# A change to a kernel

A Trainium2 kernel in raw Bass. Each change is traced through the code before it is run; then its result is given, and at the end why.

## The inputs

The reference program's inputs, by name, type and shape:

~~~text
x: float32 [12500, 64]
src: int32 [212500]
dst: int32 [212500]
edge_attr_32: float32 [212500, 32]
edge_type_200: int32 [212500]
L0_gnn_r: float32 [200, 64]
L0_gnn_W: float32 [64, 64]
L1_gnn_W1: float32 [64, 160]
L1_gnn_b1: float32 [64]
L1_gnn_W2: float32 [64, 64]
L1_gnn_b2: float32 [64]
L1_gnn_w_ih: float32 [192, 64]
L1_gnn_w_hh: float32 [192, 64]
L1_gnn_b_ih: float32 [192]
L1_gnn_b_hh: float32 [192]
L2_gnn_W1: float32 [64, 128]
L2_gnn_b1: float32 [128]
L2_gnn_W2: float32 [128, 64]
L2_gnn_b2: float32 [64]
L2_gnn_eps: float32 [1]
L3_gnn_W_l: float32 [64, 64]
L3_gnn_b_l: float32 [64]
L3_gnn_W_r: float32 [64, 64]
~~~

## The kernel

This version passes the check below. Parts that the changes do not touch are left out, as marked.

~~~python
from contextlib import ExitStack
import concourse.bass as bass
from concourse import mybir
ALU = mybir.AluOpType
ACT = mybir.ActivationFunctionType
AX_X = mybir.AxisListType.X
F32 = mybir.dt.float32
BF16 = mybir.dt.bfloat16
I32 = mybir.dt.int32
P = 128
N_NODES = 12500
N_EDGES = 212500
F = 64
# ... lines 14 to 16 left out
NP = J * P
# ... lines 18 to 22 left out
K = 8
ST = K * P
SUPERS = -(-N_EDGES // ST)
# ... lines 26 to 31 left out
ROW = F + 1
SHARE = 4
SHARE_LOG = 2
GT = 4
SPAN_GROUPS = GT * P
SPAN_ROWS = SHARE * SPAN_GROUPS
SPANS = -(-(-(-(EP + (SHARE - 1) * JU * P) // SPAN_ROWS)) // 4) * 4
# ... lines 39 to 42 left out
PACK = 2 * P
W = 80
# ... lines 45 to 47 left out
RING = 4
TURNS = SUPERS // RING
# ... lines 50 to 56 left out
def need(eng, sem, value):
    if not (isinstance(value, int) and value <= 0):
        eng.wait_ge(sem, value)
def first_then_loop(eng, n):
    yield 0
    with eng.Fori(1, n) as i:
        yield i
def first_loop_last(eng, n):
    yield 0
    with eng.Fori(1, n - 1) as i:
        yield i
    yield n - 1
def tiles_of(s):
    return LAST_TILES if isinstance(s, int) and s == SUPERS - 1 else K
def gnn_kernel(nc, x_in, src_steps, src_rows, src_cols, dst_cols, edge_t, w0bd, w1ab, w1c, w2x, wihx, whx,
               w21, b21, w22, b22, eps_in, wl3, wr3b, out):
    with ExitStack() as ctx:
        def sb(c, name, shape, dt=F32):
            return c.enter_context(nc.sbuf_tensor(name, shape, dt))
        def psum(c, name, shape, dt=F32):
            return c.enter_context(nc.psum_tensor(name, shape, dt))
        def lasting_sem(name):
            return ctx.enter_context(nc.semaphore(name))
        stage_sems = []
        def sem(name):
            stage_sems.append(nc.alloc_semaphore(name=name))
            return stage_sems[-1]
# ... lines 84 to 87 left out
        u_tab = nc.dram_tensor("u_tab", [NP, F], F32).ap()
        dinv_tab = nc.dram_tensor("dinv_tab", [J, P], F32).ap()
# ... lines 90 to 111 left out
        iotab = sb(ctx, "iotab", [P, P], BF16)
        pidx = sb(ctx, "pidx", [P, 1])
        at_row = sb(ctx, "at_row", [P, 2])
        minus_pidx = sb(ctx, "minus_pidx", [P, 1])
        zero_t = sb(ctx, "zero_t", [P, P])
# ... lines 117 to 128 left out
        def hold(eng, semaphore, value):
            if not (isinstance(value, int) and value <= 0):
                eng.wait_ge(semaphore, value)
                eng.sem_inc(passed, 1)
# ... lines 133 to 190 left out
        with ExitStack() as ph:
# ... lines 192 to 251 left out
            with nc.Block() as block:
# ... lines 253 to 298 left out
                def _(act):
# ... lines 300 to 307 left out
                    nc.scalar.activation(w2x_sb[0:F, F + 1:F + 2], w2x_sb[0:F, F:F + 1], ACT.Copy,
                                         scale=-1.0).then_inc(b2_negated, 1)
# ... lines 310 to 316 left out
                    for j in range(J):
                        nc.scalar.activation(h_nm[:, j, :], x_nm[:, j, :], ACT.Identity,
                                             bias=stat[:, 1, j:j + 1]).then_inc(x_centered, 1)
# ... lines 320 to 327 left out
                    nc.scalar.activation(stat[:, 3, :], stat[:, 2, :], ACT.Sqrt, scale=1.0 / F,
                                         bias=eps_c[:, 0:1]).then_inc(x_rooted, 1)
                    act.wait_ge(rstd_ready, 1)
                    for j in range(J):
                        nc.scalar.activation(h_nm[:, j, :], h_nm[:, j, :], ACT.Relu,
                                             scale=stat[:, 4, j:j + 1]).then_inc(x_scaled, 1)
# ... lines 334 to 338 left out
                def _(dve):
# ... lines 340 to 346 left out
                    def codes(tiles):
                        step(dve.tensor_scalar(code_i[:, 0, tiles], cols_i[:, 0, tiles], P - 1, None, ALU.bitwise_and))
                        step(dve.tensor_scalar(code_i[:, 1, tiles], cols_i[:, 0, tiles], 7, None, ALU.arith_shift_right))
                        settled()
                        dve.tensor_copy(src_lo[:, tiles], code_i[:, 0, tiles]).then_inc(his_coded, 1)
                        dve.tensor_copy(hi_b[:, tiles], code_i[:, 1, tiles]).then_inc(his_coded, 1)
                        settled()
                    def one_hots(low, high):
# ... lines 355 to 465 left out
                def _(pe):
                    def count(low, high):
# ... lines 468 to 479 left out
                    pe.matmul(ps_deg[:, 0:J], identb[:, :], zero_b[:, 0:J], start=True, stop=False,
                              skip_group_check=True)
# ... lines 482 to 506 left out
        def window_parts_of(s, eng, table=meta):
            word = eng.value_load(table[0:1, bass.ds(s, 1)], min_val=0, max_val=BASE_MAX * PACK + PACK - 1)
            return word // PACK, word % PACK
        def window_parts(i, b, eng, table=meta):
            return window_parts_of(2 * i + b, eng, table)
        def before(eng, s):
            return eng.value_load(cumx[0:1, bass.ds(s, 1)], min_val=0, max_val=SUPERS * PACK)
        def further(eng, base, w):
            return nc.s_assert_within(base + (w + 1) * W, 0, BASE_MAX, skip_runtime_bounds_check_because=
                                      "windows end with the one that holds the greatest destination")
        end_stage()
        with ExitStack() as ph:
            rel = sb(ph, "rel", [P, 2, K])
            relb = sb(ph, "relb", [P, 2, K], BF16)
# ... lines 521 to 528 stand in the diff
            one_lo = sb(ph, "one_lo0", [P, 2, K, P], BF16)
            one_hi = sb(ph, "one_hi0", [P, 2, K, JU], BF16)
            dup = sb(ph, "dup", [P, 2, K, P], BF16)
            next_at = sb(ph, "next_at", [P, 2, JU])
            picked = sb(ph, "picked", [P, 2, K // 2, JU])
            at_f = sb(ph, "at_f", [P, 2, K // 2])
            row_at = sb(ph, "row_at", [P, RING, K], I32)
            msg = sb(ph, "msg", [P, RING, K, ROW])
            ps_dst = psum(ph, "ps_dst", [P, K, P])
            ps_msg = psum(ph, "ps_msg", [P, 2, K, F])
# ... lines 539 to 550 stand in the diff
                                         "at_summed", "at_ready", "cleared"))
            CODED = K + 2
            with nc.Block() as block:
                @block.sync
                def _(sp):
                    dinv_of = dinv_tab.rearrange("j (p a) -> (j p) a", a=1)
# ... lines 557 to 570 stand in the diff
                                         ).then_inc(lo_in[1 - b], 16)
                            with sp.If(more > 0):
                                seen = before(sp, s)
# ... lines 574 to 582 stand in the diff
                        sp.wait_ge(lo_in[b], 16 * (SUPERS // 2 + (b == 0)))
                @block.vector
                def _(dve):
                    def relate(b, s):
                        need(dve, dst_spread, s - 1)
                        dve.tensor_scalar(rel[:, b, :], dstf[:, bass.ds(s * K, K)], base_all[:, bass.ds(s, 1)], -1.0,
                                          ALU.subtract, ALU.max).then_inc(rel_f, 1)
                        dve.wait_ge(rel_f, s + 1)
                        dve.tensor_scalar(relb[:, b, :], rel[:, b, :], float(P), None, ALU.min).then_inc(rel_ready, 1)
                    def codes(b, s, loaded):
                        tiles = bass.ds(s * K, K)
                        need(dve, at_done, K * (s - 1))
                        need(dve, at_read, 2 * (s - 1))
                        dve.tensor_tensor(one_lo[:, b, :, :], ps_const[:, 1:2, :].to_broadcast([P, K, P]),
                                          lo_f[:, tiles, None].to_broadcast([P, K, P]), ALU.is_equal).then_inc(coded, 1)
                        dve.tensor_tensor(one_hi[:, b, :, :], ps_const[:, 1:2, 0:JU].to_broadcast([P, K, JU]),
                                          hi_f[:, tiles, None].to_broadcast([P, K, JU]), ALU.is_equal).then_inc(coded, 1)
                        hold(dve, lo_in[b], loaded)
                        for k in range(K):
                            dve.scalar_tensor_tensor(out=dup[:, b, k, :], in0=lo_row[:, b, k * P:(k + 1) * P],
                                                     scalar=lo_f[:, bass.ds(s * K + k, 1)], in1=ps_const[:, 0, :],
                                                     op0=ALU.is_equal, op1=ALU.mult).then_inc(coded, 1)
                    def places(i, r, h):
# ... lines 606 to 608 left out
                        dve.tensor_tensor(picked[:, h, :, :], ps_at[:, h, :, 0:JU],
                                          one_hi[:, r % 2, K // 2 * h:K // 2 * (h + 1), :], ALU.mult).then_inc(at_read, 1)
# ... lines 611 to 613 left out
                        hold(dve, sent[r], LANDED * i)
                        hold(dve, at_summed, 2 * s + h + 1)
                        dve.tensor_copy(row_at[:, r, K // 2 * h:K // 2 * (h + 1)], at_f[:, h, :]).then_inc(at_ready, 1)
# ... lines 617 to 639 stand in the diff
                                dve.drain()
                                with dve.Fori(0, more) as w:
                                    hold(dve, dstx_spread, seen + w + 1)
                                    dve.tensor_scalar(relx[:, :], relx[:, :], -float(W), None, ALU.add)
                                    dve.drain()
                                    dve.tensor_scalar(relxb[:, :], relx[:, :], -1.0, float(P), ALU.max,
                                                      ALU.min).then_inc(relx_ready, 1)
                                    hold(dve, msg_main, s + 1)
# ... lines 648 to 654 stand in the diff
                def _(pe):
                    def spread(b, s):
                        need(pe, hot_ready, s)
                        pe.wait_ge(rel_ready, s + 1)
                        for k in range(K):
# ... lines 660 to 677 stand in the diff
                    pe.sem_inc(msgx_done, 1)
# ... lines 679 to 701 stand in the diff
                                        last = pe.matmul(ps_dst[:, k, :], relxb[:, k:k + 1].to_broadcast([P, P]),
                                                         identb[:, :], start=True, stop=True)
                                    last.then_inc(dstx_spread, 1)
# ... lines 705 to 716 stand in the diff
                        hold(act, next_added, t + 1)
                        hold(act, at_done, t - 1)
                        nc.scalar.activation(next_at[:, k % 2, :], ps_next[:, 0:JU], ACT.Copy).then_inc(next_kept, 1)
                    def square_lo(b, s, h, loaded):
                        hold(act, lo_in[b], loaded)
                        hold(act, lo_turned, 2 * s + h - 1)
                        nc.scalar.activation(lo_sq[:, h, :], lo_row[:, b, h * (ST // 2):(h + 1) * (ST // 2)], ACT.Square,
                                             bias=minus_pidx[:, 0:1]).then_inc(lo_squared, 1)
                    def turn_lo(b, s, h):
                        hold(act, lo_squared, 2 * s + h + 1)
                        hold(act, at_done, K * (s - 1))
                        nc.scalar.activation(lo_t[:, b, h * (K // 2):(h + 1) * (K // 2), :].rearrange("p k e -> p (k e)"),
                                             lo_sq[:, h, :], ACT.Relu, bias=1.0, scale=-1.0).then_inc(lo_turned, 1)
# ... lines 730 to 733 left out
                    for i in first_then_loop(act, TURNS):
                        for r in range(RING):
# ... lines 736 to 740 left out
                                    square_lo(1 - b, s + 1, k // 2, 32 * i + 16 * ((r + 1) // 2 + 1))
                                if k in (1, 3):
                                    turn_lo(1 - b, s + 1, k // 2)
# ... lines 744 to 750 stand in the diff
                    for i in first_loop_last(pool, TURNS):
                        for r in range(RING):
                            s = RING * i + r
                            hold(pool, msg_copied, 2 * s + 2)
# ... lines 755 to 760 left out
                    for r in range(RING):
                        pool.wait_ge(sent[r], LANDED * TURNS - 16 * (K - LAST_TILES) * (r == RING - 1))
        end_stage()
        early.close()
        with ExitStack() as ph:
            SPAN_TURNS = SPANS // RING
            landed_rows = sb(ph, "landed_rows", [P, RING, GT, SHARE, ROW])
            pairs = sb(ph, "pairs", [P, 2, GT, 2, F])
            shares_of = sb(ph, "shares_of", [P, 2, GT, F])
            hot = sb(ph, "hot0", [P, 2, GT, P])
            heads = sb(ph, "heads", [1, SPANS + 1])
            head_rows = sb(ph, "head_rows", [1, 2, SPANS])
# ... lines 773 to 788 stand in the diff
                return word // PACK2, word % PACK2
            with nc.Block() as block:
                @block.sync
                def _(sp):
                    first_rows = sorted_tab.rearrange("(a s r) f -> a s (r f)", a=1, r=SPAN_ROWS)
                    sp.dma_start(heads[:, 0:SPANS, None], first_rows[:, :, F:ROW], allow_slow_non_contiguous=True).then_inc(heads_in, 16)
                    for i in first_then_loop(sp, SPAN_TURNS):
# ... lines 796 to 802 stand in the diff
                                         .rearrange("(p n) f -> p (n f)", p=P)).then_inc(landed[r], 16)
                @block.gpsimd
                def _(pool):
                    for i in first_then_loop(pool, SPAN_TURNS):
                        for r in range(RING):
                            s = RING * i + r
                            b = r % 2
                            hold(pool, seg_main, s - 1)
                            hold(pool, seg_past, s - 1)
                            hold(pool, paired, s + 1)
                            pool.tensor_tensor(shares_of[:, b, :, :], pairs[:, b, :, 0, :], pairs[:, b, :, 1, :],
                                               ALU.add).then_inc(grouped, 1)
                @block.vector
                def _(dve):
                    def one_hots(r, base):
                        return dve.scalar_tensor_tensor(
                            out=hot[:, r % 2, :, :], in0=ps_iota[:, 0:1, :].to_broadcast([P, GT, P]), scalar=base,
                            in1=landed_rows[:, r, :, 0, F:ROW].to_broadcast([P, GT, P]), op0=ALU.add, op1=ALU.is_equal)
                    def accumulate(r, s):
                        b = r % 2
                        base, more = span_parts(s, dve)
# ... lines 824 to 826 left out
                        dve.tensor_tensor(cols, cols, ps_seg[0:F, b, 0, :], ALU.add).then_inc(acc_done, 1)
                        with dve.If(more > 0):
                            hold(dve, acc_done, s + 1)
                            dve.tensor_copy(base_x[:, :], span_base[:, bass.ds(s, 1)])
                            dve.drain()
                            with dve.Fori(0, more) as w:
                                dve.tensor_scalar(base_x[:, :], base_x[:, :], float(P), None, ALU.add)
                                dve.drain()
                                one_hots(r, base_x[:, 0:1]).then_inc(segx_hot, 1)
                                dve.drain()
                                seen = dve.value_load(more_r[0:1, 0, bass.ds(s, 1)], min_val=0, max_val=SPANS * PACK2)
                                hold(dve, segx_done, seen + w + 1)
                                far = acc_t[0:F, bass.ds(nc.s_assert_within(
                                    base + (w + 1) * P, 0, BASE_MAX, skip_runtime_bounds_check_because=
                                    "spans end with the window that holds the greatest source"), P)]
                                dve.tensor_tensor(far, far, ps_seg[0:F, b, 0, :], ALU.add)
                                dve.drain()
                        dve.sem_inc(sums_past, 1)
# ... lines 845 to 850 stand in the diff
                    dve.tensor_tensor(more_r[:, 0, :], heads[:, 1:SPANS + 1], heads[:, 0:SPANS],
                                      ALU.subtract).then_inc(meta_step, 1)
                    dve.wait_ge(meta_step, 1)
                    dve.tensor_scalar(more_r[:, 1, :], more_r[:, 0, :], 7, None, ALU.arith_shift_right).then_inc(meta_step, 1)
                    dve.wait_ge(meta_step, 2)
                    dve.tensor_copy(head_rows[:, 0, :], more_r[:, 1, :]).then_inc(meta_step, 1)
                    dve.wait_ge(meta_step, 3)
                    dve.scalar_tensor_tensor(out=span_meta[:, :], in0=heads[:, 0:SPANS], scalar=float(PACK2),
                                             in1=head_rows[:, 0, :], op0=ALU.mult, op1=ALU.add).then_inc(meta_step, 1)
                    dve.tensor_tensor_scan(head_rows[:, 1, :], head_rows[:, 0, :], head_rows[:, 0, :], 0.0, ALU.add,
                                           ALU.bypass).then_inc(meta_step, 1)
                    dve.wait_ge(meta_step, 5)
                    dve.tensor_tensor(more_r[:, 0, :], head_rows[:, 1, :], head_rows[:, 0, :],
                                      ALU.subtract).then_inc(meta_step, 1)
                    dve.wait_ge(base_spread, 1)
                    dve.tensor_copy(span_base[:, :], ps_base[:, 0:SPANS + 1]).then_inc(base_kept, 1)
                    dve.wait_ge(base_kept, 1)
                    dve.wait_ge(meta_step, 6)
                    for i in first_then_loop(dve, SPAN_TURNS):
                        for r in range(RING):
                            s = RING * i + r
                            hold(dve, grouped, s - 1)
# ... lines 873 to 883 stand in the diff
                        for k in range(GT):
                            last = pe.matmul(ps_seg[0:F, b, 0, :], shares_of[:, b, k, :], hot[:, b, k, :], start=(k == 0),
                                             stop=(k == GT - 1))
                        return last
                    def further_products(b, s):
                        base, more = span_parts(s, pe)
                        with pe.If(more > 0):
                            seen = pe.value_load(more_r[0:1, 0, bass.ds(s, 1)], min_val=0, max_val=SPANS * PACK2)
                            with pe.Fori(0, more) as w:
                                hold(pe, segx_hot, seen + w + 1)
                                products(b).then_inc(segx_done, 1)
                            pe.drain()
                        pe.sem_inc(seg_past, 1)
                    pe.wait_ge(one_set, 1)
                    pe.wait_ge(tail_set, 1)
                    pe.wait_ge(heads_in, 16)
                    pe.matmul(ps_base[:, 0:SPANS + 1], one_row[:, :], heads[:, :], start=True,
                              stop=True).then_inc(base_spread, 1)
                    pe.wait_ge(meta_step, 6)
# ... lines 903 to 915 stand in the diff
            AB = 2
            LAG = 13
            ends = (7, 14, 20, GROUPS)
# ... lines 919 to 925 left out
            out_ready, upd_ready, x_updated = (sem(f"n0_{n}") for n in ("out_ready", "upd_ready", "x_updated"))
            turned, turned_copied, ab_done, ab_copied = (
                sem(f"n0_{n}") for n in ("turned", "turned_copied", "ab_done", "ab_copied"))
            ab_out = [sem(f"n0_ab_out{b}") for b in range(3)]
            def chunk_of(g):
                return sum(g >= e for e in ends)
            with nc.Block() as block:
                @block.sync
                def _(sp):
                    for g in range(GROUPS):
                        sp.wait_ge(ab_copied, g + 1)
                        for end, tab in enumerate((a_tab, b_tab)):
                            rows_of = tab[g * GN:(g + 1) * GN, :].rearrange("(j p) f -> p j f", p=P)
                            sp.dma_start(rows_of, ab[:, g % 3, end, :, :]).then_inc(ab_out[g % 3], 16)
                    for b in range(3):
                        sp.wait_ge(ab_out[b], 32 * len(range(b, GROUPS, 3)))
                @block.gpsimd
                def _(pool):
                    for g in range(GROUPS):
                        cols = slice(g * JG, (g + 1) * JG)
                        pool.wait_ge(upd_ready, g + 1)
                        pool.tensor_tensor(x_nm[:, cols, :], x_nm[:, cols, :], upd[:, g % 3, :, :],
                                           ALU.add).then_inc(x_updated, 1)
                @block.vector
                def _(dve):
                    for g in range(GROUPS):
# ... lines 952 to 954 left out
                        dve.tensor_tensor(upd[:, g % 3, :, :], ps_out[:, g % AB, 0:JG, :],
                                          dinv[:, g * JG:(g + 1) * JG, None].to_broadcast([P, JG, F]),
                                          ALU.mult).then_inc(upd_ready, 1)
# ... lines 958 to 1050 left out
        with ExitStack() as ph:
# ... lines 1052 to 1060 left out
            hot = sb(ph, "hot1", [P, 2, K, W])
            act_rows = sb(ph, "act_rows", [P, 2, K, F + 1])
            ps_dst = psum(ph, "ps_dst1", [P, K, P])
            ps_pre = psum(ph, "ps_pre", [P, 2, K, F])
            ps_seg = psum(ph, "ps_seg1", [P, 2, 4, P])
            ps_iota = psum(ph, "ps_iota1", [P, 4, P])
            idx_in, win_in, edge_in, landed = ([sem(f"l1_{n}{r}") for r in range(RING)]
                                               for n in ("idx_in", "win_in", "edge_in", "landed"))
            edge_w_in = sem("l1_edge_w_in")
            iota_set, cleared, ones_ready, win_x, rel_f, rel_ready, dst_spread, hot_t_ready, hot_ready = (
                sem(f"l1_{n}") for n in ("iota_set", "cleared", "ones_ready", "win_x", "rel_f", "rel_ready", "dst_spread",
                                         "hot_t_ready", "hot_ready"))
            relx_ready, dstx_spread, hotx_ready, prex_done, segx_hot, segx_done = (
                sem(f"l1_{n}") for n in ("relx_ready", "dstx_spread", "hotx_ready", "prex_done", "segx_hot", "segx_done"))
            pre_main, pre_done, pre_added, act_ready, seg_main, acc_done = (
                sem(f"l1_{n}") for n in ("pre_main", "pre_done", "pre_added", "act_ready", "seg_main", "acc_done"))
            with nc.Block() as block:
                @block.sync
                def _(sp):
                    for i in first_then_loop(sp, TURNS):
                        for r in range(RING):
                            s = RING * i + r
                            base, more = window_parts_of(s, sp)
# ... lines 1084 to 1098 left out
                def _(pool):
                    gather_rows(pool, idx, idx_in, a_tab, a_rows, landed, pre_added)
                @block.vector
                def _(dve):
                    def one_hots(b, offsets):
                        return dve.tensor_tensor(hot[:, b, :, :], ps_iota[:, 0:1, 0:W].to_broadcast([P, K, W]),
                                                 offsets[:, :, None].to_broadcast([P, K, W]), ALU.is_equal)
# ... lines 1106 to 1111 left out
                    def relate(b, s):
                        need(dve, dst_spread, s - 1)
                        need(dve, hot_ready, s - 1)
                        dve.tensor_scalar(rel[:, b, :], dstf[:, bass.ds(s * K, K)], base_all[:, bass.ds(s, 1)], -1.0,
                                          ALU.subtract, ALU.max).then_inc(rel_f, 1)
                        dve.wait_ge(rel_f, s + 1)
                        dve.tensor_scalar(relb[:, b, :], rel[:, b, :], float(P), None, ALU.min).then_inc(rel_ready, 1)
# ... lines 1119 to 1123 left out
                    def further_sums(b, s):
                        base, more = window_parts_of(s, dve)
# ... lines 1126 to 1140 left out
                    for i in first_loop_last(dve, TURNS):
                        for r in range(RING):
                            s = RING * i + r
                            b = r % 2
                            last_base, more = window_parts_of(s, dve, meta_lag)
# ... lines 1146 to 1182 left out
                    base, more = window_parts_of(SUPERS - 1, dve)
# ... lines 1184 to 1186 left out
                def _(pe):
                    def spread(b, s):
                        need(pe, hot_t_ready, s)
                        pe.wait_ge(rel_ready, s + 1)
                        for k in range(K):
                            last = pe.matmul(ps_dst[:, k, :], relb[:, b, k:k + 1].to_broadcast([P, P]), identb[:, :],
                                             start=True, stop=True)
                        last.then_inc(dst_spread, 1)
# ... lines 1195 to 1202 left out
                    def further_sums(b, s):
                        base, more = window_parts_of(s, pe)
# ... lines 1205 to 1216 left out
                    for i in first_then_loop(pe, TURNS):
                        for r in range(RING):
                            s = RING * i + r
                            b = r % 2
                            last_base, more = window_parts_of(s, pe, meta_lag)
# ... lines 1222 to 1251 left out
                            pe.matmul(ps_pre[:, b, K - 1, :], zero_t[0:ENDS, :], ends_w[:, r, :], start=False, stop=True,
                                      skip_group_check=True).then_inc(pre_done, 1)
# ... lines 1254 to 1257 left out
                def _(act):
                    for r in range(RING):
                        act.dma_start(ends_w[W:ENDS, r, :], w1c).then_inc(edge_w_in, 16)
                    act.wait_ge(ones_ready, 1)
                    for i in first_then_loop(act, TURNS):
                        for r in range(RING):
                            s = RING * i + r
                            b = r % 2
                            hold(act, pre_added, s + 1)
                            nc.scalar.activation(act_rows[:, b, :, 0:F], pre[:, b, :, :], ACT.Relu).then_inc(act_ready, 1)
# ... lines 1268 to 1289 left out
                def _(sp):
                    sp.dma_start(cnt_tab.rearrange("(a j) p -> a (j p)", a=1), acc_t[F:F + 1, :]).then_inc(cnt_out, 16)
                    sp.wait_ge(cnt_out, 16)
                    sp.dma_start(cnt_j[:, :], cnt_tab).then_inc(cnt_back, 16)
                    sp.wait_ge(cnt_back, 16)
                    norm.store(sp, h2_tab, 1)
# ... lines 1296 to 1407 left out
        def edge_sums(layer, table):
            with ExitStack() as ph:
# ... lines 1410 to 1412 left out
                hot = sb(ph, f"hot{layer}", [P, 2, K, W])
                ps_seg = psum(ph, f"ps_seg{layer}", [P, 2, 4, P])
                ps_iota = psum(ph, f"ps_iota{layer}", [P, 4, P])
# ... lines 1416 to 1428 left out
                landed = [sem(f"l{layer}_landed{r}") for r in range(RING)]
                cleared, iota_set, rel_ready, hot_ready, seg_main, seg_done, acc_done, segx_hot, segx_done = (
# ... lines 1431 to 1434 left out
                    def _(sp):
                        load_indices(sp, idx, idx_in, landed)
                    @block.gpsimd
                    def _(pool):
                        gather_rows(pool, idx, idx_in, table, rows_of, landed, seg_done)
                    @block.vector
                    def _(dve):
                        def one_hots(b, offsets):
                            return dve.tensor_tensor(hot[:, b, :, :], ps_iota[:, 0:1, 0:W].to_broadcast([P, K, W]),
                                                     offsets[:, :, None].to_broadcast([P, K, W]), ALU.is_equal)
# ... lines 1445 to 1496 left out
                        def _(act):
                            for i in first_then_loop(act, TURNS):
                                hold(act, pair_turned, i)
                                nc.scalar.activation(h_pair[:, :, :], h_nm[:, bass.ds(2 * i, 2), :],
                                                     ACT.Copy).then_inc(pair_staged, 1)
# ... lines 1502 to 1624 left out
                def _(sp):
                    norm.store(sp, h3_tab, 2)
# ... lines 1627 to 1640 left out
                def _(pe):
                    for g in range(NG):
                        if g >= 4:
                            pe.wait_ge(meaned, g - 3)
                        for q in range(GB):
                            j = g * GB + q
                            last = pe.matmul(ps_l[:, g % 4, q, :], acc_t[:, j * P:(j + 1) * P], wl3_sb[:, :],
                                             start=True, stop=True)
                        last.then_inc(l_done, 1)
# ... lines 1650 to 1667 left out
                def _(pool):
                    for g in range(NG):
                        cols = slice(g * GB, (g + 1) * GB)
                        pool.wait_ge(meaned, g + 1)
                        pool.tensor_tensor(lin[:, g % LIN, :, :], lin[:, g % LIN, :, :], h_nm[:, cols, :],
                                           ALU.add).then_inc(summed, 1)
                @block.sync
                def _(sp):
                    first = 0
                    for end in ends:
                        cc = slice(first * GB, end * GB)
                        sp.wait_ge(x_done, end)
                        sp.dma_start(by_node(out)[:, cc, :], x_nm[:, cc, :]).then_inc(stored, 16)
                        first = end
                    sp.wait_ge(stored, 16 * len(ends))
# ... lines 1683 to 1748 left out
~~~

## The check

Each version is built for the chip and then run in the instruction-level simulator with its race detector on. The run must end, and the outputs must be finite and agree with the reference within bounds. A version can fail by a data race, a semaphore race, a deadlock, NaN or inf, wrong values, a read of memory that it has not written, or a refusal by the build. The simulator fills memory that was never written with NaN and refuses most reads of bytes that still belong to an earlier tile.

## Change 1, to the kernel above

~~~diff
--- before.py
+++ after.py
@@ -521,8 +521,8 @@
             relx = sb(ph, "relx", [P, K])
             relxb = sb(ph, "relxb", [P, K], BF16)
             hot_t = sb(ph, "hot_t", [P, 2, K, P])
-            u_win = sb(ph, "u_win", [P, 2, F])
-            d_win = sb(ph, "d_win", [P, 2, 1])
+            u_win = sb(ph, "u_win", [P, RING, F])
+            d_win = sb(ph, "d_win", [P, RING, 1])
             lo_row = sb(ph, "lo_row", [P, 2, ST], BF16)
             lo_sq = sb(ph, "lo_sq", [P, 2, ST // 2], BF16)
             lo_t = sb(ph, "lo_t", [P, 2, K, P])
@@ -539,12 +539,12 @@
             ps_at = psum(ph, "ps_at0", [P, 2, K // 2, P])
             ps_next = psum(ph, "ps_next", [P, 4 * P])
             ps_const = psum(ph, "ps_const", [P, 4, P])
-            win_in = [sem(f"l0_win_in{b}") for b in range(2)]
+            win_in = [sem(f"l0_win_in{r}") for r in range(RING)]
             lo_in = [sem(f"l0_lo_in{b}") for b in range(2)]
             win_x, rel_f, rel_ready, dst_spread, hot_ready, consts_set = (
                 sem(f"l0_{n}") for n in ("win_x", "rel_f", "rel_ready", "dst_spread", "hot_ready", "consts_set"))
-            relx_ready, dstx_spread, hotx_ready, msgx_done, msg_main, msg_done, msg_copied = (
-                sem(f"l0_{n}") for n in ("relx_ready", "dstx_spread", "hotx_ready", "msgx_done", "msg_main", "msg_done",
+            relx_ready, dstx_spread, hotx_ready, msgx_done, msg_main, msg_past, msg_copied = (
+                sem(f"l0_{n}") for n in ("relx_ready", "dstx_spread", "hotx_ready", "msgx_done", "msg_main", "msg_past",
                                          "msg_copied"))
             coded, lo_squared, lo_turned, next_added, next_kept, at_done, at_read, at_summed, at_ready, cleared = (
                 sem(f"l0_{n}") for n in ("coded", "lo_squared", "lo_turned", "next_added", "next_kept", "at_done", "at_read",
@@ -557,14 +557,20 @@
                     sp.dma_start(lo_row[:, 0, :], lo_tab[0:1, :].to_broadcast([P, ST])).then_inc(lo_in[0], 16)
                     sp.wait_ge(table_stored, 16 * CHUNKS)
                     sp.wait_ge(dinv_stored, 16)
-                    for i in first_then_loop(sp, TURNS):
+                    def load_windows(r, s):
+                        base, more = window_parts_of(s, sp)
+                        hold(sp, msg_main, s - RING + 1)
+                        hold(sp, msg_past, s - RING + 1)
+                        sp.dma_start(d_win[:, r, :], dinv_of[bass.ds(base, P), :]).then_inc(win_in[r], 16)
+                        sp.dma_start(u_win[:, r, :], u_tab[bass.ds(base, P), :]).then_inc(win_in[r], 16)
+                    load_windows(0, 0)
+                    for i in first_loop_last(sp, TURNS):
                         for r in range(RING):
                             s = RING * i + r
                             b = r % 2
+                            if not (isinstance(s, int) and s == SUPERS - 1):
+                                load_windows((r + 1) % RING, s + 1)
                             base, more = window_parts_of(s, sp)
-                            hold(sp, msg_done, s - 1)
-                            sp.dma_start(d_win[:, b, :], dinv_of[bass.ds(base, P), :]).then_inc(win_in[b], 16)
-                            sp.dma_start(u_win[:, b, :], u_tab[bass.ds(base, P), :]).then_inc(win_in[b], 16)
                             hold(sp, lo_squared, 2 * s)
                             hold(sp, coded, CODED * s)
                             sp.dma_start(lo_row[:, 1 - b, :], lo_tab[bass.ds(s + 1, 1), :].to_broadcast([P, ST])
@@ -574,9 +580,9 @@
                                 with sp.Fori(0, more) as w:
                                     hold(sp, msg_main, s + 1)
                                     hold(sp, msgx_done, seen + w + 1)
-                                    sp.dma_start(d_win[:, b, :],
+                                    sp.dma_start(d_win[:, r, :],
                                                  dinv_of[bass.ds(further(sp, base, w), P), :]).then_inc(win_x, 16)
-                                    sp.dma_start(u_win[:, b, :],
+                                    sp.dma_start(u_win[:, r, :],
                                                  u_tab[bass.ds(further(sp, base, w), P), :]).then_inc(win_x, 16)
                                     hold(sp, win_x, (seen + w + 1) * 32)
                     for b in range(2):
@@ -617,23 +623,30 @@
                     dve.tensor_copy(ps_const[:, 0, :], later[:, :]).then_inc(consts_set, 1)
                     dve.tensor_copy(ps_const[:, 1, :], iotab[:, :]).then_inc(consts_set, 1)
                     dve.wait_ge(consts_set, 2)
+                    def hot_rows(i, r, s):
+                        need(dve, msg_main, s - 1)
+                        need(dve, msg_past, s - 1)
+                        dve.wait_ge(dst_spread, s + 1)
+                        hold(dve, win_in[r], 32 * i + 32)
+                        dve.tensor_scalar(hot_t[:, r % 2, :, :], ps_dst[:, :, :], at_row[:, 0:1], d_win[:, r, 0:1],
+                                          ALU.is_equal, ALU.mult).then_inc(hot_ready, 1)
                     relate(0, 0)
                     codes(0, 0, 16)
-                    for i in first_then_loop(dve, TURNS):
+                    hot_rows(0, 0, 0)
+                    for i in first_loop_last(dve, TURNS):
                         for r in range(RING):
                             s = RING * i + r
                             b = r % 2
+                            is_last = isinstance(s, int) and s == SUPERS - 1
                             word = dve.value_load(meta[0:1, bass.ds(s, 1)], min_val=0, max_val=BASE_MAX * PACK + PACK - 1)
                             more = word % PACK
-                            need(dve, msg_done, s - 1)
-                            dve.wait_ge(dst_spread, s + 1)
-                            hold(dve, win_in[b], 64 * i + 32 * (r // 2 + 1))
-                            dve.tensor_scalar(hot_t[:, b, :, :], ps_dst[:, :, :], at_row[:, 0:1], d_win[:, b, 0:1],
-                                              ALU.is_equal, ALU.mult).then_inc(hot_ready, 1)
-                            relate(1 - b, s + 1)
-                            codes(1 - b, s + 1, 32 * i + 16 * ((r + 1) // 2 + 1))
-                            for h in range(2):
-                                places(i, r, h)
+                            if not is_last:
+                                relate(1 - b, s + 1)
+                                codes(1 - b, s + 1, 32 * i + 16 * ((r + 1) // 2 + 1))
+                            places(i, r, 0)
+                            if not is_last:
+                                hot_rows(i + (r + 1) // RING, (r + 1) % RING, s + 1)
+                            places(i, r, 1)
                             with dve.If(more > 0):
                                 seen = before(dve, s)
                                 dve.tensor_copy(relx[:, :], rel[:, b, :])
@@ -648,7 +661,7 @@
                                     hold(dve, msgx_done, seen + w + 1)
                                     hold(dve, dstx_spread, seen + w + 2)
                                     hold(dve, win_x, (seen + w + 1) * 32)
-                                    dve.tensor_scalar(hot_t[:, b, :, :], ps_dst[:, :, :], at_row[:, 0:1], d_win[:, b, 0:1],
+                                    dve.tensor_scalar(hot_t[:, b, :, :], ps_dst[:, :, :], at_row[:, 0:1], d_win[:, r, 0:1],
                                                       ALU.is_equal, ALU.mult).then_inc(hotx_ready, 1)
                                     dve.drain()
                 @block.tensor
@@ -660,18 +673,24 @@
                             last = pe.matmul(ps_dst[:, k, :], relb[:, b, k:k + 1].to_broadcast([P, P]), identb[:, :],
                                              start=True, stop=True)
                         last.then_inc(dst_spread, 1)
-                    def place(b, s, k):
-                        h, q = divmod(k, K // 2)
+                    def count(b, s, k):
                         if k == 0:
                             pe.wait_ge(coded, CODED * (s + 1))
                         hold(pe, next_kept, K * s + k + 1)
                         pe.matmul(ps_next[:, 0:JU], one_lo[:, b, k, :], one_hi[:, b, k, :], start=False, stop=False,
                                   skip_group_check=True).then_inc(next_added, 1)
+                    def look_up(b, s, k):
+                        h, q = divmod(k, K // 2)
+                        if k == 0:
+                            pe.wait_ge(coded, CODED * (s + 1))
+                        hold(pe, next_kept, K * s + k + 1)
                         if q == 0:
                             pe.wait_ge(lo_turned, 2 * s + h + 1)
                             need(pe, at_read, 2 * s + h - 1)
                         pe.matmul(ps_at[:, h, q, 0:JU], lo_t[:, b, k, :], next_at[:, k % 2, :], start=True, stop=False,
                                   skip_group_check=True)
+                    def add_earlier(b, k):
+                        h, q = divmod(k, K // 2)
                         pe.matmul(ps_at[:, h, q, 0:JU], dup[:, b, k, :], one_hi[:, b, k, :], start=False, stop=True,
                                   skip_group_check=True).then_inc(at_done, 1)
                     pe.sem_inc(dstx_spread, 1)
@@ -679,23 +698,34 @@
                     pe.matmul(ps_next[:, 0:JU], ident[:, :], first_at[:, :], start=True, stop=False,
                               skip_group_check=True).then_inc(next_added, 1)
                     spread(0, 0)
-                    for i in first_then_loop(pe, TURNS):
+                    count(0, 0, 0)
+                    for i in first_loop_last(pe, TURNS):
                         for r in range(RING):
                             s = RING * i + r
                             b = r % 2
+                            is_last = isinstance(s, int) and s == SUPERS - 1
                             word = pe.value_load(meta[0:1, bass.ds(s, 1)], min_val=0, max_val=BASE_MAX * PACK + PACK - 1)
                             more = word % PACK
                             for k in range(K):
-                                place(b, s, k)
+                                look_up(b, s, k)
                                 if k == 0:
                                     need(pe, msg_copied, 2 * (s - 1))
-                                    hold(pe, win_in[b], 64 * i + 32 * (r // 2 + 1))
+                                    hold(pe, win_in[r], 32 * i + 32)
                                     pe.wait_ge(hot_ready, s + 1)
-                                last = pe.matmul(ps_msg[:, b, k, :], hot_t[:, b, k, :], u_win[:, b, :], start=(k == 0),
-                                                 stop=False, skip_group_check=True)
+                                last = pe.matmul(ps_msg[:, b, k, :], hot_t[:, b, k, :], u_win[:, r, :], start=(k == 0),
+                                                 stop=(k == K - 1), skip_group_check=True)
+                                add_earlier(b, k)
+                                if k < K - 1:
+                                    count(b, s, k + 1)
+                                elif not is_last:
+                                    count(1 - b, s + 1, 0)
+                                if k == K // 2 - 1 and not is_last:
+                                    spread(1 - b, s + 1)
                             last.then_inc(msg_main, 1)
                             with pe.If(more > 0):
                                 seen = before(pe, s)
+                                if not is_last:
+                                    hold(pe, hot_ready, s + 2)
                                 with pe.Fori(0, more) as w:
                                     hold(pe, relx_ready, seen + w + 1)
                                     for k in range(K):
@@ -705,12 +735,11 @@
                                     hold(pe, hotx_ready, seen + w + 1)
                                     hold(pe, win_x, (seen + w + 1) * 32)
                                     for k in range(K):
-                                        last = pe.matmul(ps_msg[:, b, k, :], hot_t[:, b, k, :], u_win[:, b, :],
-                                                         start=False, stop=False, skip_group_check=True)
+                                        last = pe.matmul(ps_msg[:, b, k, :], hot_t[:, b, k, :], u_win[:, r, :],
+                                                         start=False, stop=(k == K - 1), skip_group_check=True)
                                     last.then_inc(msgx_done, 1)
-                            pe.matmul(ps_msg[:, b, K - 1, :], zero_t[:, :], u_win[:, b, :], start=False, stop=True,
-                                      skip_group_check=True).then_inc(msg_done, 1)
-                            spread(1 - b, s + 1)
+                                pe.drain()
+                            pe.sem_inc(msg_past, 1)
                 @block.scalar
                 def _(act):
                     def keep_next(t, k):
@@ -744,7 +773,8 @@
                             nc.scalar.activation(acc_t[0:F, bass.ds(s * F, F)], zero_t[0:F, 0:F], ACT.Copy).then_inc(cleared, 1)
                             hold(act, sent[r], LANDED * i)
                             nc.scalar.activation(msg[:, r, :, F], srcf[:, bass.ds(s * K, K)], ACT.Copy).then_inc(msg_copied, 1)
-                            hold(act, msg_done, s + 1)
+                            hold(act, msg_main, s + 1)
+                            hold(act, msg_past, s + 1)
                             nc.scalar.activation(msg[:, r, :, 0:F], ps_msg[:, b, :, :], ACT.Copy).then_inc(msg_copied, 1)
                 @block.gpsimd
                 def _(pool):
@@ -773,16 +803,21 @@
             more_r = sb(ph, "more_r", [1, 2, SPANS], I32)
             span_meta = sb(ph, "span_meta", [1, SPANS], I32)
             span_base = sb(ph, "span_base", [P, SPANS + 1])
+            offsets_a = sb(ph, "offsets_a", [P, GT])
+            off_sq = sb(ph, "off_sq", [P, GT, P], BF16)
+            iota_a = sb(ph, "iota_a", [P, P])
             base_x = sb(ph, "base_x", [P, 1])
             one_row = sb(ph, "one_row", [1, P])
             ps_seg = psum(ph, "ps_seg0", [P, 2, 4, P])
             ps_iota = psum(ph, "ps_iota0", [P, 4, P])
             ps_base = psum(ph, "ps_base0", [P, 4 * P])
             landed = [sem(f"s0_landed{r}") for r in range(RING)]
-            (heads_in, tail_set, one_set, iota_set, meta_step, base_spread, base_kept, paired, hot_ready, grouped, seg_main,
+            hot_ready = [sem(f"s0_hot_ready{b}") for b in range(2)]
+            off_ready, off_squared = sem("s0_off_ready"), sem("s0_off_squared")
+            (heads_in, tail_set, one_set, iota_set, meta_step, base_spread, base_kept, paired, grouped, seg_main,
              seg_past, acc_done, sums_past, segx_hot, segx_done) = (
                 sem(f"s0_{n}") for n in ("heads_in", "tail_set", "one_set", "iota_set", "meta_step", "base_spread",
-                                         "base_kept", "paired", "hot_ready", "grouped", "seg_main", "seg_past", "acc_done",
+                                         "base_kept", "paired", "grouped", "seg_main", "seg_past", "acc_done",
                                          "sums_past", "segx_hot", "segx_done"))
             def span_parts(s, eng):
                 word = eng.value_load(span_meta[0:1, bass.ds(s, 1)], min_val=0, max_val=BASE_MAX * PACK2 + PACK2 - 1)
@@ -796,7 +831,7 @@
                         for r in range(RING):
                             s = RING * i + r
                             hold(sp, paired, s - RING + 1)
-                            hold(sp, hot_ready, s - RING + 1)
+                            hold(sp, hot_ready[r % 2], 2 * i + r // 2 - 1)
                             hold(sp, sums_past, s - RING + 1)
                             sp.dma_start(landed_rows[:, r, :, :, :].rearrange("p g n f -> p (g n f)"),
                                          sorted_tab[bass.ds(s * SPAN_ROWS, SPAN_ROWS), :]
@@ -845,6 +880,7 @@
                     dve.tensor_copy(ps_iota[:, 0, :], iotab[:, :]).then_inc(iota_set, 1)
                     dve.memset(one_row[:, :], 1.0).then_inc(one_set, 1)
                     dve.memset(heads[:, SPANS:SPANS + 1], float(PAD_NODE)).then_inc(tail_set, 1)
+                    dve.tensor_copy(iota_a[:, :], iotab[:, :]).then_inc(iota_set, 1)
                     dve.wait_ge(iota_set, 1)
                     dve.wait_ge(tail_set, 1)
                     dve.wait_ge(heads_in, 16)
@@ -873,11 +909,35 @@
                             hold(dve, landed[r], 16 * i + 16)
                             dve.tensor_tensor(pairs[:, r % 2, :, :, :], landed_rows[:, r, :, 0:2, 0:F],
                                               landed_rows[:, r, :, 2:4, 0:F], ALU.add).then_inc(paired, 1)
-                            hold(dve, seg_main, s - 1)
-                            one_hots(r, span_base[:, bass.ds(s, 1)]).then_inc(hot_ready, 1)
+                            if r % 2 == 0:
+                                hold(dve, seg_main, s - 1)
+                                one_hots(r, span_base[:, bass.ds(s, 1)]).then_inc(hot_ready[0], 1)
                             if not (isinstance(s, int) and s == 0):
                                 accumulate((r - 1) % RING, s - 1)
                     accumulate(RING - 1, SPANS - 1)
+                @block.scalar
+                def _(act):
+                    act.wait_ge(iota_set, 2)
+                    act.wait_ge(base_kept, 1)
+                    for i in first_then_loop(act, SPAN_TURNS):
+                        for r in (1, 3):
+                            s = RING * i + r
+                            odd = 2 * i + r // 2
+                            hold(act, off_squared, GT * odd)
+                            hold(act, landed[r], 16 * i + 16)
+                            nc.scalar.activation(offsets_a[:, :], landed_rows[:, r, :, 0, F], ACT.Identity,
+                                                 bias=span_base[:, bass.ds(s, 1)], scale=-1.0).then_inc(off_ready, 1)
+                            hold(act, off_ready, odd + 1)
+                            hold(act, hot_ready[1], odd)
+                            for k in range(GT):
+                                nc.scalar.activation(off_sq[:, k, :], iota_a[:, :], ACT.Square,
+                                                     bias=offsets_a[:, k:k + 1]).then_inc(off_squared, 1)
+                            hold(act, off_squared, GT * odd + GT)
+                            hold(act, seg_main, s - 1)
+                            hold(act, seg_past, s - 1)
+                            hold(act, sums_past, s - 1)
+                            nc.scalar.activation(hot[:, 1, :, :], off_sq[:, :, :], ACT.Relu, bias=1.0,
+                                                 scale=-1.0).then_inc(hot_ready[1], 1)
                 @block.tensor
                 def _(pe):
                     def products(b):
@@ -903,13 +963,13 @@
                     for i in first_then_loop(pe, SPAN_TURNS):
                         for r in range(RING):
                             s = RING * i + r
+                            if not (isinstance(s, int) and s == 0):
+                                further_products((r - 1) % 2, s - 1)
                             hold(pe, acc_done, s - 1)
                             hold(pe, sums_past, s - 1)
                             hold(pe, grouped, s + 1)
-                            hold(pe, hot_ready, s + 1)
+                            hold(pe, hot_ready[r % 2], 2 * i + r // 2 + 1)
                             products(r % 2).then_inc(seg_main, 1)
-                            if not (isinstance(s, int) and s == 0):
-                                further_products((r - 1) % 2, s - 1)
                     further_products(1, SPANS - 1)
         end_stage()
         with ExitStack() as ph:
~~~

### Trace

1. The hunks, in order.
- `u_win`, `d_win` grow from 2 to `RING` slots; `win_in` becomes four semaphores; `msg_done` becomes `msg_past`.
- Sync: `load_windows` prefetches window s+1 into slot (r+1)%4; further windows load into slot r.
- Vector: `hot_rows` for s+1 moves between `places(i, r, 0)` and `places(i, r, 1)`, ahead of the `If(more > 0)` body of step s; it writes `hot_t`, reads `ps_dst`, `d_win`.
- Tensor: `place` splits into `count`, `look_up`, `add_earlier`; `spread(s+1)` moves to k=3; `hold(pe, hot_ready, s + 2)` opens the further branch; the closing zero matmul gives way to `pe.drain()` and `sem_inc(msg_past)`.
- Scalar: the `msg` copy waits on `msg_main` and `msg_past`.
- Span stage: new `offsets_a`, `off_sq`, `iota_a`; `hot_ready` splits in two; a new Scalar block writes `hot[:, 1]`; a second Vector increment of `iota_set`.
- Span Tensor loop: `further_products(s-1)` moves before `products(s)`.

2. Counts of `win_in[r]`. ST = 1024, SUPERS = ceil(212500/1024) = 208, TURNS = 52. Each `load_windows` adds 32 to one slot, once per turn. `hot_rows(i + (r + 1) // RING, (r + 1) % RING, s + 1)` at i=0, r=3 waits `win_in[0] >= 64`: loads for s=0 and s=4. At i=51, r=2 it waits `win_in[3] >= 32*51+32 = 1664`, 52 loads. The counts match. Can load s+4 fill the count early? It holds `msg_main >= s+1`, which follows the Tensor wait on that slot, so it cannot.

3. Reuse of slot r. The readers of step s-4 are `hot_rows`, VectorE's further `tensor_scalar` into `hot_t` and the `ps_msg` matmuls. `hold(sp, msg_main, s - RING + 1)` covers the main matmuls, which waited `hot_ready`; `msg_past` follows `pe.drain()` after the further ones, which waited `hotx_ready`. When `more` is 0, `sem_inc(msg_past)` alone is no completion signal. The Trainium skill, "PSUM — Partial Sum Buffer", states that a sequencer-side increment can fire while a matmul is in flight, and that a drain waits for idle. Every user of `msg_past` also holds `msg_main`, attached to the last matmul, and matmuls complete in program order. Closed.

4. `hot_rows(s+1)` at Vector step s. It needs `msg_main >= s` and `msg_past >= s`, both from Tensor step s-1. Tensor step s-1's further branch needs `hot_ready >= s+1` (Vector step s-1) and `relx_ready`, `hotx_ready` (Vector step s-1's `If`), all earlier in Vector order. It needs `dst_spread >= s+2`, given at Tensor step s after k=3; `spread` needs `hot_ready >= s+1` and `rel_ready >= s+2`, from `relate` at the top of Vector step s. `look_up(b, s, 4)` needs `at_read >= 2s`, from step s-1. No cycle on these lines. The waits inside `places` (lines 606 to 608, 611 to 613) are left out.

5. `ps_dst`, shared by `spread` and the further spread. `spread(s+1)` overwrites it after `hot_rows(s)` through `need(pe, hot_ready, s+1)`, and after step s-1's further reads through `hold(pe, hotx_ready, ...)` in Tensor step s-1. The further spread of step s overwrites the data of s+1 only after `hold(pe, hot_ready, s + 2)`; `hot_rows(s+1)` precedes Vector's `If`, so the wait is reachable. At s=207, `pe.wait_ge(hot_ready, s + 1)` at k=0 already covers the last read.

6. `rel[:, b]` is copied in step s's `If` with `dve.drain()` after it; `relate(s+2)` comes a step later. `relb[:, 1-b]` is rewritten under `need(dve, dst_spread, s - 1)`, unchanged. Further `d_win[:, r]` loads hold `msg_main >= s+1` and `msgx_done`, and touch slot r while the prefetch uses r+1. Sync's load for s+1 precedes its own `If`, so `hot_rows(s+1)` is not starved.

7. `ps_next`. `count(s, k)` with t = 8s+k holds `next_kept >= t+1`, increments `next_added` to t+2; `keep_next(t+1)` holds `next_added >= t+2` and `at_done >= t`, given by `add_earlier(t-1)`, issued before `count(t)`. `look_up(t)` reads `next_at[:, k % 2]` under `next_kept >= t+1`. Does `codes(s+2)` overwrite `one_lo` under a count? It needs `at_done >= 8(s+1)`; `add_earlier(s,7)` follows `count(s,7)` in matmul order. `count(1 - b, s + 1, 0)` at k=7 needs `next_kept >= 8s+9`, so Scalar must run `keep_next(8s+8)` without `msg_main >= s+1`... and the increment of `msg_main` is attached to `last`, issued before that count; `msg_past` is issued after it.

8. That last point needs following. Scalar step s holds `msg_past >= s+1` before the `msg` copy. Tensor reaches `sem_inc(msg_past)` of step s only after `count(1 - b, s + 1, 0)` is past `hold(pe, next_kept, K*(s+1) + 1)`. `hold` is a wait followed by `sem_inc(passed)`, so the sequencer stops there. For s=0 that is `next_kept >= 9`, the ninth `keep_next`, t=8. If Scalar step s runs t = 8s..8s+7, the ninth call lies after the hold on `msg_past >= 1`, and both engines stop. If it runs t = 8s+1..8s+8, with t=0 ahead of the loop, there is no cycle. The calls to `keep_next` (lines 730 to 733, 736 to 740) are left out, and the passing code admits either form. The printed lines do not decide it.

9. `ps_at` and `ps_msg` accumulation. `ps_at[:, h]` is 4×128 fp32, one bank per h. `look_up` with `start=True` clears that bank's bits and sets its own columns; only a `ps_msg` matmul, in another bank, comes before `add_earlier`, which accumulates. `ps_msg[:, b]` is 8×64 fp32, one bank, started at k=0 only. `stop` has no effect on the bits, by the same page. Scalar reads it after both holds; rewriting waits `msg_copied >= 2(s-1)`.

10. `iota_set`. Both increments come from Vector copies on a strict FIFO queue. `dve.wait_ge(iota_set, 1)` was met by one increment; now two ordered increments from one engine exist, and the first is the `ps_iota` copy. Scalar waits for 2. A single ordered source leaves the wait unambiguous.

11. The Scalar block. `offsets_a = base - row`; Square of `iota + offset` is 0 where `iota + base == row`; Relu(1 - sq) gives 1 there and 0 for any integer square ≥ 1, which bf16 rounding keeps ≥ 1. This equals `one_hots`. Square, Relu, Identity with pointer bias on SBUF appear as legal forms; the bias with a register slice on `span_base` is new, written before `base_kept`. Same-engine hazards: `off_squared >= 4*odd` before rewriting `offsets_a`, `off_ready`, `hot_ready[1] >= odd` before rewriting `off_sq`, `off_squared >= 4*odd+4` before Relu.

12. `hot[:, 1]`. Scalar at odd s holds `seg_main`, `seg_past`, `sums_past >= s-1`, covering span s-2's readers and Vector's further writes. `sums_past` is a bare `sem_inc`, but further writes end in drains. Vector's further `one_hots` for odd s follow `acc_done >= s+1`, after `products(s)`. For even s, `hot[:, 0]` is written after `accumulate(s-2)` in Vector order and `seg_main >= s-1`. Sync's `hot_ready[r % 2] >= 2i + r//2 - 1`: s=5 gives 1, span 1, whose Relu follows the `landed_rows` read. Tensor at s=3 waits `hot_ready[1] >= 2`. Correct.

13. Reordered `further_products(s-1)`: it needs `accumulate(s-1)`, at Vector step s, which needs `grouped >= s-1`, `seg_main >= s-1` and the sum over `products(s-1)`, all earlier. Pool's `seg_past >= s-1` is reachable.

14. Weighing. No printed line shows a certain fault. The open point is step 8, a possible deadlock resting on omitted lines. The riskiest new access is the further spread over `ps_dst`, closed by `hold(pe, hot_ready, s + 2)`. The forecast is a pass, with moderate confidence.

Verdict before the run: it passes the check (chance of passing: 52 in 100).

### Result

The version passed the check. It also gave the right result on a Trainium2 chip.

## Why change 1 passed

A near version failed with a data race:

~~~text
PsumBankConflict: PSUM bank conflict (core 0): Activation READ(ps_iota0) and the earlier DVE READ(ps_iota0) both use PSUM bank 2, partitions 0-31, and nothing orders them: the earlier instruction is DVE instruction #4232 and engine Activation is only synchronized with DVE instructions through #4230.
[cut]
~~~

From that version to this one (the hunks that bear on the fault; one other is left out):

~~~diff
--- before.py
+++ after.py
@@ -801,4 +806,5 @@
             offsets_a = sb(ph, "offsets_a", [P, GT])
             off_sq = sb(ph, "off_sq", [P, GT, P], BF16)
+            iota_a = sb(ph, "iota_a", [P, P])
             base_x = sb(ph, "base_x", [P, 1])
             one_row = sb(ph, "one_row", [1, P])
@@ -875,4 +881,5 @@
                     dve.memset(one_row[:, :], 1.0).then_inc(one_set, 1)
                     dve.memset(heads[:, SPANS:SPANS + 1], float(PAD_NODE)).then_inc(tail_set, 1)
+                    dve.tensor_copy(iota_a[:, :], iotab[:, :]).then_inc(iota_set, 1)
                     dve.wait_ge(iota_set, 1)
                     dve.wait_ge(tail_set, 1)
@@ -911,5 +918,5 @@
                 @block.scalar
                 def _(act):
-                    act.wait_ge(iota_set, 1)
+                    act.wait_ge(iota_set, 2)
                     act.wait_ge(base_kept, 1)
                     for i in first_then_loop(act, SPAN_TURNS):
@@ -924,5 +931,5 @@
                             hold(act, hot_ready[1], odd)
                             for k in range(GT):
-                                nc.scalar.activation(off_sq[:, k, :], ps_iota[:, 0, :], ACT.Square,
+                                nc.scalar.activation(off_sq[:, k, :], iota_a[:, :], ACT.Square,
                                                      bias=offsets_a[:, k:k + 1]).then_inc(off_squared, 1)
                             hold(act, off_squared, GT * odd + GT)
~~~

The easiest place to break was the new ScalarE block of the span stage, which builds the odd spans' one-hots while VectorE builds the even ones. VectorE's `one_hots` reads `ps_iota[:, 0:1, :]` in PSUM on all 128 partitions. In the near version the Square also read `ps_iota[:, 0, :]`. The message names that pair: an Activation read and a DVE read of `ps_iota0`, bank 2, partitions 0-31, with Activation synchronized only through #4230 and the DVE read at #4232, likely a `one_hots` call. No ScalarE wait before the Square covers the latest `one_hots`.

The rule comes from the Trainium skill, "PSUM — Partial Sum Buffer": two engines on one bank and quadrant at once collide, reads against reads included, with an error status and wrong data. The message agrees. The near version on a chip: not run. In the kernel before the change, the printed span lines touch `ps_iota` from VectorE alone.

This version feeds the Square from the SBUF tile `iota_a[:, :]`, so ScalarE touches no PSUM in this stage. `dve.tensor_copy(iota_a[:, :], iotab[:, :]).then_inc(iota_set, 1)` writes it, and `act.wait_ge(iota_set, 2)` waits for both copies. VectorE's own `dve.wait_ge(iota_set, 1)` still means the `ps_iota` copy, which is issued first on its FIFO queue.

The trace in hindsight. Steps 10 and 11 came nearest to the deciding lines: they closed the `iota_set` counts and noted SBUF operands for the Square. The trace never asked why `iota_a` exists or tested a ScalarE read of `ps_iota` against `one_hots`. Step 14 named the further spread over `ps_dst` as riskiest instead. Step 8 rested on the left-out `keep_next` calls. The pass settles it: the ninth `keep_next` comes before ScalarE's hold on `msg_past >= 1`, so no cycle forms. Step 4 rested on the left-out waits in `places`, which the pass also settles. The register-sliced bias on `span_base`, new in step 11, built and gave right results.

To carry over. When part of a VectorE loop moves to ScalarE, list every PSUM operand of the moved instructions, read-only constants included. Two engines reading one bank and quadrant need an order between them, such as a semaphore, or one of them reads a copy elsewhere: in another bank or, as here, in SBUF.
